# Wavelet mix kernel: start-up analysis spread over all PSUM banks, fewer scale-building copies, and a re-cut tensor-engine loop

A Trainium2 kernel in raw Bass, reviewed for correctness before it was run.

## The reference

~~~python
import numpy as np
import jax
import jax.numpy as jnp
def _softmax(x, axis=-1):
    return jax.nn.softmax(x, axis=axis)
def _gelu(x):
    return jax.nn.gelu(x, approximate=True)
def _silu(x):
    return jax.nn.silu(x)
def _sigmoid(x):
    return jax.nn.sigmoid(x)
def _layernorm(x, axis=-1, eps=1e-5):
    m = jnp.mean(x, axis=axis, keepdims=True)
    v = jnp.var(x, axis=axis, keepdims=True)
    return (x - m) / jnp.sqrt(v + eps)
def _scatter_add(tgt, idx, src, axis=0):
    return tgt.at[idx].add(src)
def _segment_sum(src, seg, n):
    return jax.ops.segment_sum(src, seg, n)
kernel_name = 'mk_conv_seq_d1_conv_nhwc64_3f3014'
def setup_inputs(seed: int = 0):
    np.random.seed(seed)
    _w = jnp.asarray
    def _rec_inputs():
        import jax
        import jax.numpy as jnp
        _gk = jax.random.key(seed)
        x = -8.161e-05 + 0.9999 * jax.random.normal(jax.random.fold_in(_gk, 1), (8, 512, 207, 64), jnp.float32)
        return x
    x = _rec_inputs()
    def _L0_conv_setup():
        import jax, jax.numpy as jnp
        import numpy as np
        from jax import lax
        _DEC_LO = np.array([-0.010597401784997278, 0.032883011666982945, 0.030841381835986965, -0.18703481171888114, -0.02798376941698385, 0.6308807679295904, 0.7148465705525415, 0.23037781330885523], dtype=np.float32)
        _DEC_HI = np.array([-0.23037781330885523, 0.7148465705525415, -0.6308807679295904, -0.02798376941698385, 0.18703481171888114, 0.030841381835986965, -0.032883011666982945, -0.010597401784997278], dtype=np.float32)
        _L = 8
        _LEVEL = 3
        _ANA_K = jnp.asarray(np.stack([_DEC_LO[::-1].copy(), _DEC_HI[::-1].copy()]))[:, None, :]
        _SYN_K = jnp.asarray(np.stack([_DEC_LO, _DEC_HI]))[None, :, :]
        def _dwt(sig):
            out = lax.conv_general_dilated(sig[:, None, :], _ANA_K, (2,), [(_L - 2, _L - 1)], dimension_numbers=('NCH', 'OIH', 'NCH'))
            return (out[:, 0], out[:, 1])
        def _idwt(ca, cd):
            lhs = jnp.stack([ca, cd], axis=1)
            out = lax.conv_general_dilated(lhs, _SYN_K, (1,), [(1, 1)], lhs_dilation=(2,), dimension_numbers=('NCH', 'OIH', 'NCH'))
            return out[:, 0]
        key = jax.random.key(seed)
        ks = jax.random.split(key, 4)
        B, T, N, D = (8, 512, 207, 64)
        x = jax.random.normal(ks[0], (B, T, N, D), dtype=jnp.float32)
        component_weights = jax.random.normal(ks[1], (_LEVEL + 1, 1, 1, D, 1), dtype=jnp.float32) * 0.2
        proj_w = jax.random.normal(ks[2], (D, D), dtype=jnp.float32) * (1.0 / np.sqrt(D).astype(np.float32))
        proj_b = jax.random.normal(ks[3], (D,), dtype=jnp.float32) * 0.01
        return {'x': x, 'component_weights': component_weights, 'proj_w': proj_w, 'proj_b': proj_b}
    _L0_conv_all = _L0_conv_setup()
    _L0_conv_in = {k: v for k, v in _L0_conv_all.items() if k in ('component_weights', 'proj_w', 'proj_b', )}
    del _L0_conv_all
    return {
        "x": x,
        "L0_conv_component_weights": _L0_conv_in["component_weights"],
        "L0_conv_proj_w": _L0_conv_in["proj_w"],
        "L0_conv_proj_b": _L0_conv_in["proj_b"],
    }
def reference(x, L0_conv_component_weights, L0_conv_proj_w, L0_conv_proj_b):
    import jax
    import jax.numpy as jnp
    def _L0_conv_ref(x, component_weights, proj_w, proj_b):
        import jax, jax.numpy as jnp
        import numpy as np
        from jax import lax
        _DEC_LO = np.array([-0.010597401784997278, 0.032883011666982945, 0.030841381835986965, -0.18703481171888114, -0.02798376941698385, 0.6308807679295904, 0.7148465705525415, 0.23037781330885523], dtype=np.float32)
        _DEC_HI = np.array([-0.23037781330885523, 0.7148465705525415, -0.6308807679295904, -0.02798376941698385, 0.18703481171888114, 0.030841381835986965, -0.032883011666982945, -0.010597401784997278], dtype=np.float32)
        _L = 8
        _LEVEL = 3
        _ANA_K = jnp.asarray(np.stack([_DEC_LO[::-1].copy(), _DEC_HI[::-1].copy()]))[:, None, :]
        _SYN_K = jnp.asarray(np.stack([_DEC_LO, _DEC_HI]))[None, :, :]
        def _dwt(sig):
            out = lax.conv_general_dilated(sig[:, None, :], _ANA_K, (2,), [(_L - 2, _L - 1)], dimension_numbers=('NCH', 'OIH', 'NCH'))
            return (out[:, 0], out[:, 1])
        def _idwt(ca, cd):
            lhs = jnp.stack([ca, cd], axis=1)
            out = lax.conv_general_dilated(lhs, _SYN_K, (1,), [(1, 1)], lhs_dilation=(2,), dimension_numbers=('NCH', 'OIH', 'NCH'))
            return out[:, 0]
        B, T, N, D = x.shape
        sig = x.transpose(0, 2, 3, 1).reshape(-1, T)
        a = sig
        details = []
        for _ in range(_LEVEL):
            a, d = _dwt(a)
            details.append(d)
        coeffs = [a] + details[::-1]
        w = component_weights.reshape(_LEVEL + 1, D)
        enh = []
        for i, c in enumerate(coeffs):
            m = c.shape[-1]
            enh.append((c.reshape(-1, D, m) * w[i][None, :, None]).reshape(-1, m))
        rec = enh[0]
        for d in enh[1:]:
            rec = _idwt(rec[:, :d.shape[-1]], d)
        Tr = rec.shape[-1]
        if Tr > T:
            rec = rec[:, :T]
        elif Tr < T:
            rec = jnp.pad(rec, ((0, 0), (0, T - Tr)))
        xr = rec.reshape(B, N, D, T).transpose(0, 3, 1, 2)
        return x + xr @ proj_w.T + proj_b
    def _gn(v, G=32, eps=1e-5):
        B_, H_, W_, C_ = v.shape
        g = v.reshape(B_, H_, W_, G, C_ // G)
        m = jnp.mean(g, axis=(1, 2, 4), keepdims=True)
        s = jnp.var(g, axis=(1, 2, 4), keepdims=True)
        return ((g - m) / jnp.sqrt(s + eps)).reshape(v.shape)
    def _ln_c(v, eps=1e-6):
        m = jnp.mean(v, axis=-1, keepdims=True)
        s = jnp.var(v, axis=-1, keepdims=True)
        return (v - m) / jnp.sqrt(s + eps)
    def _ln_t(v, eps=1e-5):
        m = jnp.mean(v, axis=-1, keepdims=True)
        s = jnp.var(v, axis=-1, keepdims=True)
        return (v - m) / jnp.sqrt(s + eps)
    def _to_tokens(v):
        B_, H_, W_, C_ = v.shape
        return v.reshape(B_, H_ * W_, C_)
    def _from_tokens(t, like):
        return t.reshape(like.shape)
    x = _L0_conv_ref(x, L0_conv_component_weights, L0_conv_proj_w, L0_conv_proj_b)
    return x
_drawn_inputs = setup_inputs
def setup_inputs(seed=0):
    import zlib
    import numpy as np
    out = dict(_drawn_inputs(seed))
    spreads = {}
    factors = {'L0_conv_proj_b': 4.73}
    for name, (base, spread) in spreads.items():
        noise = np.random.default_rng([zlib.crc32(name.encode()), seed]).standard_normal(out[name].shape)
        drawn = base * np.exp(spread * noise) if base else spread * noise
        out[name] = jnp.asarray(drawn.astype(out[name].dtype))
    for name, factor in factors.items():
        out[name] = (out[name] * factor).astype(out[name].dtype)
    return out
~~~

## The kernel before

This version passed the check below.

~~~python
import concourse.bass as bass
from concourse import mybir
from contextlib import ExitStack
import itertools
import numpy as np
BATCH, TIME, NODES, CHANNELS = 8, 512, 207, 64
LEVELS = 3
COMPONENTS = LEVELS + 1
PERIOD = 2 ** LEVELS
WINDOW = 128
WINDOWS = TIME // WINDOW
HALF = WINDOW // 2
STEP = HALF // PERIOD
CORE = [STEP, STEP, 2 * STEP, 4 * STEP]
HALO = [6, 6, 5, 3]
HALO_COLS = sum(HALO)
HALF_COLS = HALF + HALO_COLS
QUAD = 32
PART_WINDOWS = 2
PARTS = WINDOWS // PART_WINDOWS
PART_COLS = PART_WINDOWS * WINDOW + HALO_COLS
SEAM = PART_WINDOWS * WINDOW
TAIL_AT = PART_COLS + SEAM
PAIR_COLS = TAIL_AT + QUAD
PAIR = 2 * CHANNELS
PAIRS = 4
GROUP = PAIRS * PAIR
NODE_COLS = GROUP // 2
ORDER = [2, 3, 0, 1]
PLACE = [ORDER.index(w) for w in range(WINDOWS)]
UNITS = [(2, 3), (0, 1)]
LATE, EARLY = 0, 1
HIGH_AT, LOW_AT = 0, QUAD
BIAS_AT = HALO_COLS
BIAS_PARTS = 3
SLOTS = 4
SLOT_NODES = 18
SLOT_PAIRS = SLOT_NODES // 2
SLOT = SLOT_NODES * CHANNELS
SLOTS_ALL = BATCH * NODES // SLOT_NODES
TURNS = SLOTS_ALL // SLOTS
GROUPS = SLOTS * SLOT_PAIRS // PAIRS
COEF_SETS = 3
DEC_LO = np.array([-0.010597401784997278, 0.032883011666982945, 0.030841381835986965, -0.18703481171888114,
                   -0.02798376941698385, 0.6308807679295904, 0.7148465705525415, 0.23037781330885523], np.float32)
DEC_HI = np.array([-0.23037781330885523, 0.7148465705525415, -0.6308807679295904, -0.02798376941698385,
                   0.18703481171888114, 0.030841381835986965, -0.032883011666982945, -0.010597401784997278],
                  np.float32)
def level_matrices(n):
    taps = len(DEC_LO)
    m = (n + 2 * taps - 3 - taps) // 2 + 1
    ana = np.zeros((2, m, n))
    syn = np.zeros((2, n, m))
    for f, h in enumerate((DEC_LO, DEC_HI)):
        for k in range(m):
            for j in range(taps):
                t = 2 * k + j - (taps - 2)
                if 0 <= t < n:
                    ana[f, k, t] = h[taps - 1 - j]
        for t in range(n):
            for j in range(taps):
                q = t + j - 1
                if q >= 0 and q % 2 == 0 and q // 2 < m:
                    syn[f, t, q // 2] = h[j]
    return ana, syn
def half_columns(half):
    cols = []
    for i in range(COMPONENTS):
        cols += [(i, half * CORE[i] + k) for k in range(HALO[i])]
    for i in range(COMPONENTS):
        cols += [(i, half * CORE[i] + k) for k in range(HALO[i], CORE[i])]
    for i in range(COMPONENTS):
        cols += [(i, (half + 1) * CORE[i] + k) for k in range(HALO[i])]
    return cols
def constant_matrices():
    n, to_parent, from_parent = TIME, np.eye(TIME), np.eye(TIME)
    analysis, synthesis = [], []
    for _ in range(LEVELS):
        ana, syn = level_matrices(n)
        analysis.insert(0, ana[1] @ to_parent)
        synthesis.insert(0, from_parent @ syn[1])
        to_parent, from_parent = ana[0] @ to_parent, from_parent @ syn[0]
        n = ana.shape[1]
    analysis.insert(0, to_parent)
    synthesis.insert(0, from_parent)
    half = 2
    t0 = half * HALF
    a = np.zeros((HALF, HALF_COLS), np.float32)
    for c, (i, k) in enumerate(half_columns(half)):
        a[:, c] = analysis[i][k, t0:t0 + HALF]
    own = half_columns(half)[0:HALF] + half_columns(half + 1)[0:HALF]
    s = np.stack([synthesis[i][t0:t0 + WINDOW, k] for i, k in own]).astype(np.float32)
    e = np.stack([synthesis[i][t0:t0 + WINDOW, k] for i, k in half_columns(half + 1)[HALF:]]).astype(np.float32)
    edge = np.zeros((HALF, 2, WINDOW), np.float32)
    edge[HIGH_AT:HIGH_AT + HALO_COLS, 0] = e
    edge[LOW_AT:LOW_AT + HALO_COLS, 0] = e
    edge[BIAS_AT:BIAS_AT + BIAS_PARTS, 0] = 1.0
    edge[HIGH_AT:HIGH_AT + HALO_COLS, 1] = e
    return np.concatenate([a, a]), s, np.concatenate([edge, edge]).reshape(2 * HALF, 2 * WINDOW)
def component_runs():
    cols = []
    for half in range(2 * PART_WINDOWS):
        cols += [i for i, _ in half_columns(half)[0:HALF]]
    cols += [i for i, _ in half_columns(0)[HALF:]]
    first = 0
    for i, run in itertools.groupby(cols):
        n = len(list(run))
        yield first, n, i
        first += n
def wavelet_mix(nc, x, comp_w, w_t, bias, analysis_m, synthesis_m, edge_m, out):
    fp32 = mybir.dt.float32
    fp32r = mybir.dt.float32r
    ALU = mybir.AluOpType
    ACT = mybir.ActivationFunctionType
    ENG = mybir.EngineType
    def by_window(ap):
        return ap.rearrange("b (w p) n d -> b p w (n d)", p=WINDOW)
    x_view, out_view = by_window(x), by_window(out)
    with ExitStack() as ctx:
        def sb(name, shape, dtype=fp32):
            return ctx.enter_context(nc.sbuf_tensor(name, shape, dtype))
        def pb(name, shape):
            return ctx.enter_context(nc.psum_tensor(name, shape, fp32))
        def sem(name):
            return ctx.enter_context(nc.semaphore(name))
        x_sb = sb("x_sb", [WINDOW, WINDOWS, SLOTS * SLOT])
        analysis_sb = sb("analysis_sb", [WINDOW, HALF_COLS])
        synthesis_sb = sb("synthesis_sb", [WINDOW, WINDOW])
        synthesis_hi = sb("synthesis_hi", [WINDOW, WINDOW], fp32r)
        synthesis_lo = sb("synthesis_lo", [WINDOW, WINDOW], fp32r)
        edge_sb = sb("edge_sb", [2 * HALF, 2, WINDOW])
        edge_hi = sb("edge_hi", [2 * HALF, 2, WINDOW], fp32r)
        edge_lo = sb("edge_lo", [2 * HALF, WINDOW], fp32r)
        w_sb = sb("w_sb", [PAIR, PAIR])
        warm_sb = sb("warm_sb", [PAIR, PAIR])
        comp_sb = sb("comp_sb", [PAIR, COMPONENTS])
        scale_sb = sb("scale_sb", [PAIR, PARTS, PART_COLS])
        bias_sb = sb("bias_sb", [1, GROUP])
        bias_rest = sb("bias_rest", [1, GROUP])
        bias_parts = sb("bias_parts", [1, BIAS_PARTS, GROUP], fp32r)
        coefs_sb = sb("coefs_sb", [PAIR, COEF_SETS * PAIRS, PAIR_COLS])
        proj_hi = [sb(f"proj_hi{w}", [WINDOW, GROUP], fp32r) for w in range(WINDOWS)]
        proj_lo = [sb(f"proj_lo{w}", [WINDOW, GROUP], fp32r) for w in range(WINDOWS)]
        tail_sb = sb("tail_sb", [4 * QUAD, PAIRS * QUAD])
        tail_hi = sb("tail_hi", [4 * QUAD, PAIRS * QUAD], fp32r)
        tail_lo = sb("tail_lo", [4 * QUAD, PAIRS * QUAD], fp32r)
        stack_sb = [sb(f"stack_sb{u}", [2 * HALF, GROUP], fp32r) for u in range(2)]
        coefs_ps = pb("coefs_ps", [PAIR, PARTS, 512])
        proj_ps = [pb(f"proj_ps{i}", [WINDOW, 2, 512]) for i in range(2)]
        synth_ps = [pb(f"synth_ps{i}", [WINDOW, GROUP]) for i in range(2)]
        cleared = sem("cleared")
        warm_cleared = sem("warm_cleared")
        analysis_loaded = sem("analysis_loaded")
        comp_loaded = sem("comp_loaded")
        w_loaded = sem("w_loaded")
        bias_loaded = sem("bias_loaded")
        consts_loaded = sem("consts_loaded")
        scale_built = sem("scale_built")
        hi_built = sem("hi_built")
        lo_built = sem("lo_built")
        bias_split = sem("bias_split")
        rest_built = sem("rest_built")
        stacks_set = sem("stacks_set")
        first_loaded = [sem(f"first_loaded{i}") for i in range(3)]
        loaded = [sem(f"loaded{s}") for s in range(SLOTS)]
        stored = [sem(f"stored{s}") for s in range(SLOTS)]
        half_analysed = sem("half_analysed")
        analysed = sem("analysed")
        scaled = sem("scaled")
        seamed = sem("seamed")
        projected = sem("projected")
        hi_copied = sem("hi_copied")
        lo_copied = sem("lo_copied")
        turned = sem("turned")
        tail_hi_copied = sem("tail_hi_copied")
        tail_lo_copied = sem("tail_lo_copied")
        edge_moved = {w: sem(f"edge_moved{w}") for w in (1, 2, 3)}
        tail_moved = sem("tail_moved")
        half_synthesised = sem("half_synthesised")
        synthesised = sem("synthesised")
        summed = sem("summed")
        SLOT_DMAS = 2
        WARM_UP = 18
        LAST_NODES = PAIRS * 2
        FIRST_NODES = [0, 4, 10, SLOT_NODES]
        EDGE_MOVES = 2
        TAIL_MOVES = 2 * 4
        STACK_DMAS = 4 * BIAS_PARTS
        half_rows = [slice(0, HALF), slice(HALF, 2 * HALF)]
        node_rows = [slice(0, CHANNELS), slice(CHANNELS, 2 * CHANNELS)]
        def coefs_of(g, p):
            return coefs_sb[:, (g % COEF_SETS) * PAIRS + p, :]
        def own_cols(w):
            at = (w // PART_WINDOWS) * PART_COLS + (w % PART_WINDOWS) * WINDOW
            return slice(at, at + WINDOW)
        def proj_of(w):
            return proj_ps[PLACE[w] % 2]
        def build_scale(engine, part):
            for c, n, i in component_runs():
                last = engine.tensor_copy(scale_sb[:, part, c:c + n], comp_sb[:, i:i + 1].to_broadcast([PAIR, n]))
            return last
        block = ctx.enter_context(nc.Block())
        @block.sync
        def _(sp):
            def slot_views(k, view, first=0, last=SLOT_NODES):
                s = k % SLOTS
                node = k * SLOT_NODES + first
                end = k * SLOT_NODES + last
                parts = []
                while node < end:
                    b, n = node // NODES, node % NODES
                    count = min(end - node, NODES - n)
                    at = s * SLOT + (node - k * SLOT_NODES) * CHANNELS
                    parts.append((view[b, :, :, n * CHANNELS:(n + count) * CHANNELS],
                                  x_sb[:, :, at:at + count * CHANNELS]))
                    node += count
                return parts
            def halves(parts):
                if len(parts) == SLOT_DMAS:
                    return parts
                (dram, slot), = parts
                return [(dram[:, 0:2, :], slot[:, 0:2, :]), (dram[:, 2:4, :], slot[:, 2:4, :])]
            def load_slot(k):
                for dram, slot in halves(slot_views(k, x_view)):
                    sp.dma_start(slot, dram).then_inc(loaded[k % SLOTS], 16)
            def store_slot(k):
                for dram, slot in halves(slot_views(k, out_view)):
                    sp.dma_start(dram, slot).then_inc(stored[k % SLOTS], 16)
            for i in range(3):
                (dram, slot), = slot_views(0, x_view, FIRST_NODES[i], FIRST_NODES[i + 1])
                sp.dma_start(slot, dram).then_inc(first_loaded[i], 16)
            sp.wait_ge(consts_loaded, 16 * 2)
            load_slot(1)
            sp.wait_ge(rest_built, 2)
            sp.wait_ge(bias_split, 2)
            sp.wait_ge(cleared, 2)
            for u in range(2):
                for half in range(2):
                    for part in range(BIAS_PARTS):
                        row = half * HALF + BIAS_AT + part
                        sp.dma_start(stack_sb[u][row:row + 1, :].bitcast(fp32),
                                     bias_parts[:, part, :].bitcast(fp32)).then_inc(stacks_set, 16)
            for k in range(2, SLOTS - 1):
                load_slot(k)
            for k in range(SLOTS_ALL):
                turn, s = k // SLOTS, k % SLOTS
                groups = turn * GROUPS + -(-(s + 1) * SLOT_PAIRS // PAIRS)
                if k == SLOTS_ALL - 1:
                    break
                sp.wait_ge(summed, groups * WINDOWS)
                store_slot(k)
                ahead = k + SLOTS - 1
                if ahead < SLOTS_ALL:
                    if k > 0:
                        before = k - 1
                        sp.wait_ge(stored[before % SLOTS], (before // SLOTS + 1) * 16 * SLOT_DMAS)
                    load_slot(ahead)
            last_k, groups = SLOTS_ALL - 1, TURNS * GROUPS
            (dram, slot), = slot_views(last_k, out_view, 0, SLOT_NODES - LAST_NODES)
            sp.wait_ge(summed, (groups - 1) * WINDOWS)
            sp.dma_start(dram, slot).then_inc(stored[SLOTS - 1], 16)
            (dram, slot), = slot_views(last_k, out_view, SLOT_NODES - LAST_NODES, SLOT_NODES)
            for done, first in ((2, 2), (4, 0)):
                sp.wait_ge(summed, (groups - 1) * WINDOWS + done)
                sp.dma_start(dram[:, first:first + 2, :], slot[:, first:first + 2, :]).then_inc(stored[SLOTS - 1], 16)
            for s in range(SLOTS - 1):
                sp.wait_ge(stored[s], TURNS * 16 * SLOT_DMAS)
            sp.wait_ge(stored[SLOTS - 1], (TURNS - 1) * 16 * SLOT_DMAS + 16 * 3)
        @block.gpsimd
        def _(pool):
            pool.wait_ge(comp_loaded, 2 * 16)
            build_scale(nc.gpsimd, 0).then_inc(scale_built, 1)
            def add_seam(turn, g, p):
                done = (turn * GROUPS + g) * PAIRS + p
                coefs = coefs_of(g, p)
                halo, own = coefs[:, SEAM:SEAM + HALO_COLS], coefs[:, PART_COLS:PART_COLS + HALO_COLS]
                pool.wait_ge(scaled, done + 1)
                nc.gpsimd.tensor_tensor(own, halo, own, ALU.add).then_inc(seamed, 1)
            def split_tail(turn, g):
                pool.wait_ge(tail_hi_copied, turn * GROUPS + g + 1)
                nc.gpsimd.tensor_tensor(tail_lo[:, :], tail_sb[:, :], tail_hi[:, :].bitcast(fp32),
                                        ALU.subtract).then_inc(tail_lo_copied, 1)
            def turn_of(turn, last=False):
                for g in range(GROUPS):
                    def seam_ahead(p):
                        if g + 1 < GROUPS:
                            add_seam(turn, g + 1, p)
                        elif not last:
                            add_seam(turn + 1, 0, p)
                    seam_ahead(0)
                    seam_ahead(1)
                    split_tail(turn, g)
                    seam_ahead(2)
                    seam_ahead(3)
            for p in range(PAIRS):
                add_seam(0, 0, p)
            turn_of(0)
            with nc.Fori(1, TURNS - 1, engines=(ENG.Pool,), hint_back_edge=True) as turn:
                turn_of(turn)
            turn_of(TURNS - 1, last=True)
        @block.tensor
        def _(pe):
            pe.wait_ge(warm_cleared, 1)
            for _ in range(WARM_UP):
                for rows in half_rows:
                    nc.tensor.matmul(proj_ps[0][:, rows.start // HALF, 0:HALF], warm_sb[rows, :], warm_sb[rows, 0:HALF],
                                     start=True, stop=True, skip_group_check=True)
            pe.wait_ge(analysis_loaded, 16)
            def analyse_half(w, side, start, stop):
                at = (w % PART_WINDOWS) * WINDOW + side * HALF
                return lambda cols: nc.tensor.matmul(coefs_ps[:, w // PART_WINDOWS, at:at + HALF_COLS],
                                                     x_sb[half_rows[side], w, cols], analysis_sb[half_rows[side], :],
                                                     start=start, stop=stop, skip_group_check=True)
            def pair_cols(g, p):
                local = g * PAIRS + p
                return slice(local * PAIR, (local + 1) * PAIR)
            def analyse_first(turn, g, p, first):
                local = g * PAIRS + p
                slot = local // SLOT_PAIRS
                if first and slot == 0:
                    for i in range(3):
                        if 2 * local == FIRST_NODES[i]:
                            pe.wait_ge(first_loaded[i], 16)
                elif local % SLOT_PAIRS == 0:
                    before = 0 if slot == 0 else 16 * SLOT_DMAS
                    pe.wait_ge(loaded[slot], turn * (16 * SLOT_DMAS) + before)
                if not (first and local == 0):
                    pe.wait_ge(scaled, (turn * GROUPS + g) * PAIRS + p)
                cols = pair_cols(g, p)
                analyse_half(0, 0, True, False)(cols)
                analyse_half(2, 1, True, False)(cols)
                analyse_half(1, 0, False, False)(cols)
                analyse_half(3, 1, False, False)(cols).then_inc(half_analysed, 1)
            def analyse_second(turn, g, p):
                pe.wait_ge(half_analysed, (turn * GROUPS + g) * PAIRS + (p + 1))
                cols = pair_cols(g, p)
                analyse_half(2, 0, False, False)(cols)
                analyse_half(0, 1, False, False)(cols)
                analyse_half(3, 0, False, True)(cols)
                analyse_half(1, 1, False, True)(cols).then_inc(analysed, 1)
            def project(turn, g, w, pairs, first):
                group = turn * GROUPS + g
                if pairs[0] == 0:
                    if w in UNITS[LATE]:
                        if not (first and g == 0):
                            pe.wait_ge(lo_copied, group * WINDOWS + (PLACE[w] - 1))
                    else:
                        pe.wait_ge(lo_copied, group * WINDOWS + (PLACE[w] - 1))
                        if w == ORDER[3]:
                            pe.wait_ge(turned, group + 1)
                for p in pairs:
                    if w == ORDER[0]:
                        pe.wait_ge(seamed, group * PAIRS + (p + 1))
                    for node in range(2):
                        out_cols = proj_of(w)[:, node, 0:NODE_COLS].rearrange("k (h p c) -> k h p c", h=2, p=PAIRS)
                        rows = node_rows[node]
                        mm = nc.tensor.matmul(out_cols[:, :, p, :], coefs_of(g, p)[rows, own_cols(w)],
                                              w_sb[rows, rows].rearrange("k (h c) -> k h c", h=2),
                                              start=True, stop=True, skip_group_check=True)
                if pairs[-1] == PAIRS - 1 and w != ORDER[1]:
                    mm.then_inc(projected, 1)
            def project_tail(g):
                at = (g % COEF_SETS) * PAIRS
                for node in range(2):
                    rows = node_rows[node]
                    mm = nc.tensor.matmul(proj_of(ORDER[1])[:, node, NODE_COLS:NODE_COLS + PAIRS * QUAD], w_sb[rows, :],
                                          coefs_sb[rows, at:at + PAIRS, TAIL_AT:TAIL_AT + QUAD],
                                          start=True, stop=True, skip_group_check=True)
                mm.then_inc(projected, 1)
            def products(u):
                low, high = UNITS[u]
                return [(synthesis_lo, proj_hi[low], proj_hi[high]), (synthesis_hi, proj_lo[low], proj_lo[high]),
                        (synthesis_hi, proj_hi[low], proj_hi[high])]
            def synthesise_first(turn, g, u, steps, first):
                group = turn * GROUPS + g
                if steps[0] == 0:
                    pe.wait_ge(lo_copied, group * WINDOWS + (2 * u + 2))
                    if not (first and g == 0 and u == 0):
                        pe.wait_ge(summed, group * WINDOWS + 2 * u)
                for step in steps:
                    weight, low, high = products(u)[step]
                    nc.tensor.matmul(synth_ps[0][:, :], weight[half_rows[0], :], low[half_rows[0], :],
                                     start=step == 0, stop=False, skip_group_check=True)
                    mm = nc.tensor.matmul(synth_ps[1][:, :], weight[half_rows[1], :], high[half_rows[1], :],
                                          start=step == 0, stop=False, skip_group_check=True)
                if steps[-1] == 2:
                    mm.then_inc(half_synthesised, 1)
            def synthesise_second(turn, g, u):
                group = turn * GROUPS + g
                pe.wait_ge(half_synthesised, group * 2 + (u + 1))
                for weight, low, high in products(u):
                    nc.tensor.matmul(synth_ps[1][:, :], weight[half_rows[0], :], high[half_rows[0], :],
                                     start=False, stop=False, skip_group_check=True)
                    nc.tensor.matmul(synth_ps[0][:, :], weight[half_rows[1], :], low[half_rows[1], :],
                                     start=False, stop=False, skip_group_check=True)
                if u == LATE:
                    pe.wait_ge(tail_moved, (group + 1) * TAIL_MOVES)
                    pe.wait_ge(edge_moved[3], (group + 1) * EDGE_MOVES)
                else:
                    pe.wait_ge(edge_moved[2], (group + 1) * EDGE_MOVES)
                    pe.wait_ge(edge_moved[1], (group + 1) * EDGE_MOVES)
                for weight, stop in ((edge_lo[:, :], False), (edge_hi[:, 0, :], True)):
                    nc.tensor.matmul(synth_ps[1][:, :], weight[half_rows[0], :], stack_sb[u][half_rows[0], :],
                                     start=False, stop=stop, skip_group_check=True)
                    mm = nc.tensor.matmul(synth_ps[0][:, :], weight[half_rows[1], :], stack_sb[u][half_rows[1], :],
                                          start=False, stop=stop, skip_group_check=True)
                mm.then_inc(synthesised, 1)
            def turn_of(turn, first=False, last=False):
                for g in range(GROUPS):
                    start = first and g == 0
                    behind = (turn, g - 1) if g > 0 else (turn - 1, GROUPS - 1)
                    ahead = (turn, g + 1) if g + 1 < GROUPS else (turn + 1, 0)
                    early = first and g + 1 < GROUPS
                    def first_ahead(p):
                        if not (last and g + 1 == GROUPS):
                            analyse_first(*ahead, p, early)
                    def second_ahead(p):
                        if not (last and g + 1 == GROUPS):
                            analyse_second(*ahead, p)
                    if not start:
                        synthesise_second(*behind, LATE)
                    first_ahead(0)
                    project(turn, g, 2, [0, 1, 2, 3], first)
                    second_ahead(0)
                    project(turn, g, 3, [0, 1, 2, 3], first)
                    project_tail(g)
                    first_ahead(1)
                    if not start:
                        synthesise_first(*behind, EARLY, [0, 1, 2], False)
                    second_ahead(1)
                    if not start:
                        synthesise_second(*behind, EARLY)
                    first_ahead(2)
                    project(turn, g, 0, [0, 1, 2, 3], first)
                    second_ahead(2)
                    project(turn, g, 1, [0, 1, 2, 3], first)
                    if start:
                        pe.wait_ge(lo_built, 2)
                        pe.wait_ge(stacks_set, 16 * STACK_DMAS)
                    synthesise_first(turn, g, LATE, [0], first)
                    first_ahead(3)
                    synthesise_first(turn, g, LATE, [1, 2], first)
                    second_ahead(3)
            for p in range(PAIRS):
                analyse_first(0, 0, p, True)
                analyse_second(0, 0, p)
            pe.wait_ge(w_loaded, 2 * 16)
            turn_of(0, first=True)
            with nc.Fori(1, TURNS - 1, engines=(ENG.PE,), hint_back_edge=True) as turn:
                turn_of(turn)
            turn_of(TURNS - 1, last=True)
            synthesise_second(TURNS - 1, GROUPS - 1, LATE)
            synthesise_first(TURNS - 1, GROUPS - 1, EARLY, [0, 1, 2], False)
            synthesise_second(TURNS - 1, GROUPS - 1, EARLY)
        @block.scalar
        def _(act):
            act.dma_start(analysis_sb[:, :], analysis_m).then_inc(analysis_loaded, 16)
            for half in node_rows:
                act.dma_start(comp_sb[half, :], comp_w).then_inc(comp_loaded, 16)
            act.wait_ge(cleared, 1)
            for half in node_rows:
                act.dma_start(w_sb[half, half], w_t).then_inc(w_loaded, 16)
            act.dma_start(synthesis_sb[:, :], synthesis_m).then_inc(consts_loaded, 16)
            act.dma_start(edge_sb[:, :, :].rearrange("k v t -> k (v t)"), edge_m).then_inc(consts_loaded, 16)
            act.dma_start(bias_sb[:, :], bias).then_inc(bias_loaded, 16)
            act.wait_ge(consts_loaded, 16 * 2)
            nc.scalar.activation(synthesis_hi[:, :], synthesis_sb[:, :], ACT.Copy).then_inc(hi_built, 1)
            nc.scalar.activation(edge_hi[:, :, :], edge_sb[:, :, :], ACT.Copy).then_inc(hi_built, 1)
            act.wait_ge(bias_loaded, 16)
            nc.scalar.activation(bias_parts[:, 0, :], bias_sb[:, :], ACT.Copy).then_inc(bias_split, 1)
            act.wait_ge(rest_built, 1)
            nc.scalar.activation(bias_parts[:, 1, :], bias_rest[:, :], ACT.Copy).then_inc(bias_split, 1)
            def copy_high(turn, g, w, first):
                group = turn * GROUPS + g
                act.wait_ge(projected, group * WINDOWS + (PLACE[w] + 1))
                if not (first and g == 0):
                    act.wait_ge(synthesised, group * 2 + (-1 if w in UNITS[LATE] else 0))
                    if w in edge_moved:
                        act.wait_ge(edge_moved[w], group * EDGE_MOVES)
                nc.scalar.activation(proj_hi[w][:, :].rearrange("k (n c) -> k n c", n=2),
                                     proj_of(w)[:, :, 0:NODE_COLS], ACT.Copy).then_inc(hi_copied, 1)
            def copy_tail_high(turn, g, first):
                group = turn * GROUPS + g
                act.wait_ge(turned, group + 1)
                if not (first and g == 0):
                    act.wait_ge(tail_moved, group * TAIL_MOVES)
                nc.scalar.activation(tail_hi[:, :], tail_sb[:, :], ACT.Copy).then_inc(tail_hi_copied, 1)
            def move_edge(turn, g, w, u, half, first):
                group = turn * GROUPS + g
                act.wait_ge(lo_copied, group * WINDOWS + (PLACE[w] + 1))
                if not (first and g == 0):
                    act.wait_ge(synthesised, group * 2 + (u - 1))
                for at, source in ((HIGH_AT, proj_hi[w]), (LOW_AT, proj_lo[w])):
                    rows = slice(half * HALF + at, half * HALF + at + HALO_COLS)
                    nc.scalar.activation(stack_sb[u][rows, :], source[0:HALO_COLS, :].bitcast(fp32),
                                         ACT.Copy).then_inc(edge_moved[w], 1)
            def move_tail(turn, g, first):
                group = turn * GROUPS + g
                act.wait_ge(tail_hi_copied, group + 1)
                if not (first and g == 0):
                    act.wait_ge(synthesised, group * 2 - 1)
                for at, source in ((HIGH_AT, tail_hi), (LOW_AT, tail_lo)):
                    if source is tail_lo:
                        act.wait_ge(tail_lo_copied, group + 1)
                    for q in range(4):
                        cols = slice(q * PAIRS * QUAD, (q + 1) * PAIRS * QUAD)
                        nc.scalar.activation(stack_sb[LATE][at:at + HALO_COLS, cols],
                                             source[q * QUAD:q * QUAD + HALO_COLS, :].bitcast(fp32),
                                             ACT.Copy).then_inc(tail_moved, 1)
            def turn_of(turn, first=False):
                for g in range(GROUPS):
                    behind = (turn, g - 1) if g > 0 else (turn - 1, GROUPS - 1)
                    if not (first and g == 0):
                        move_edge(*behind, 2, EARLY, 0, first and g == 1)
                        move_edge(*behind, 1, EARLY, 1, first and g == 1)
                    copy_high(turn, g, 2, first)
                    copy_high(turn, g, 3, first)
                    move_edge(turn, g, 3, LATE, 1, first)
                    copy_tail_high(turn, g, first)
                    move_tail(turn, g, first)
                    copy_high(turn, g, 0, first)
                    copy_high(turn, g, 1, first)
            turn_of(0, first=True)
            with nc.Fori(1, TURNS, engines=(ENG.Activation,), hint_back_edge=True) as turn:
                turn_of(turn)
            move_edge(TURNS - 1, GROUPS - 1, 2, EARLY, 0, False)
            move_edge(TURNS - 1, GROUPS - 1, 1, EARLY, 1, False)
        @block.vector
        def _(dve):
            nc.vector.memset(warm_sb[:, :], 0.0).then_inc(warm_cleared, 1)
            nc.vector.memset(w_sb[:, :], 0.0).then_inc(cleared, 1)
            nc.vector.memset(coefs_sb[:, :, TAIL_AT + HALO_COLS:PAIR_COLS], 0.0)
            nc.vector.memset(stack_sb[0][:, :].bitcast(fp32), 0.0)
            nc.vector.memset(stack_sb[1][:, :].bitcast(fp32), 0.0).then_inc(cleared, 1)
            dve.wait_ge(comp_loaded, 2 * 16)
            build_scale(nc.vector, 1).then_inc(scale_built, 1)
            dve.wait_ge(scale_built, 2)
            def scale_pair(turn, g, p, first):
                group = turn * GROUPS + g
                dve.wait_ge(analysed, group * PAIRS + (p + 1))
                if p == 0 and not (first and g < COEF_SETS):
                    dve.wait_ge(projected, (group - COEF_SETS + 1) * WINDOWS)
                nc.vector.tensor_tensor(
                    coefs_of(g, p)[:, 0:PARTS * PART_COLS].rearrange("c (two k) -> c two k", two=PARTS),
                    coefs_ps[:, :, 0:PART_COLS], scale_sb[:, :, :], ALU.mult).then_inc(scaled, 1)
            def split_low(turn, g, w):
                dve.wait_ge(hi_copied, (turn * GROUPS + g) * WINDOWS + (PLACE[w] + 1))
                by_node = "k (n c) -> k n c"
                nc.vector.tensor_tensor(proj_lo[w][:, :].rearrange(by_node, n=2), proj_of(w)[:, :, 0:NODE_COLS],
                                        proj_hi[w][:, :].bitcast(fp32).rearrange(by_node, n=2),
                                        ALU.subtract).then_inc(lo_copied, 1)
            def turn_tail(turn, g, first):
                group = turn * GROUPS + g
                dve.wait_ge(projected, group * WINDOWS + 2)
                if not (first and g == 0):
                    dve.wait_ge(tail_lo_copied, group)
                for node in range(2):
                    rows = node_rows[node]
                    last = nc.vector.transpose(tail_sb[rows, :],
                                               proj_of(ORDER[1])[rows, node, NODE_COLS:NODE_COLS + PAIRS * QUAD])
                last.then_inc(turned, 1)
            def add_window(turn, g, w):
                group = turn * GROUPS + g
                dve.wait_ge(synthesised, group * 2 + (PLACE[w] // 2 + 1))
                cols = x_sb[:, w, g * GROUP:(g + 1) * GROUP].rearrange("t (p q c) -> t q p c", p=PAIRS, q=4)
                rec = synth_ps[PLACE[w] % 2][:, :].rearrange("t (q p c) -> t q p c", p=PAIRS, q=4)
                nc.vector.tensor_tensor(cols, rec, cols, ALU.add).then_inc(summed, 1)
            def turn_of(turn, first=False, last=False):
                for g in range(GROUPS):
                    behind = (turn, g - 1) if g > 0 else (turn - 1, GROUPS - 1)
                    ahead = (turn, g + 1) if g + 1 < GROUPS else (turn + 1, 0)
                    def scale_ahead(p):
                        if not (last and g + 1 == GROUPS):
                            scale_pair(*ahead, p, first)
                    def add_behind(w):
                        if not (first and g == 0):
                            add_window(*behind, w)
                    if not (first and g == 0):
                        split_low(*behind, 1)
                    add_behind(2)
                    add_behind(3)
                    scale_ahead(0)
                    split_low(turn, g, 2)
                    split_low(turn, g, 3)
                    scale_ahead(1)
                    turn_tail(turn, g, first)
                    add_behind(0)
                    add_behind(1)
                    scale_ahead(2)
                    split_low(turn, g, 0)
                    scale_ahead(3)
            scale_pair(0, 0, 0, True)
            dve.wait_ge(hi_built, 2)
            nc.vector.tensor_tensor(synthesis_lo[:, :], synthesis_sb[:, :], synthesis_hi[:, :].bitcast(fp32),
                                    ALU.subtract).then_inc(lo_built, 1)
            nc.vector.tensor_tensor(edge_lo[:, :], edge_sb[:, 1, :], edge_hi[:, 1, :].bitcast(fp32),
                                    ALU.subtract).then_inc(lo_built, 1)
            scale_pair(0, 0, 1, True)
            dve.wait_ge(bias_split, 1)
            nc.vector.tensor_tensor(bias_rest[:, :], bias_sb[:, :], bias_parts[:, 0, :].bitcast(fp32),
                                    ALU.subtract).then_inc(rest_built, 1)
            scale_pair(0, 0, 2, True)
            dve.wait_ge(bias_split, 2)
            nc.vector.tensor_tensor(bias_parts[:, 2, :], bias_rest[:, :], bias_parts[:, 1, :].bitcast(fp32),
                                    ALU.subtract).then_inc(rest_built, 1)
            scale_pair(0, 0, 3, True)
            turn_of(0, first=True)
            with nc.Fori(1, TURNS - 1, engines=(ENG.DVE,), hint_back_edge=True) as turn:
                turn_of(turn)
            turn_of(TURNS - 1, last=True)
            split_low(TURNS - 1, GROUPS - 1, 1)
            for w in ORDER:
                add_window(TURNS - 1, GROUPS - 1, w)
def kernel(x, L0_conv_component_weights, L0_conv_proj_w, L0_conv_proj_b):
    import concourse.bacc as bacc
    from concourse.bass_utils import run_bass_kernel_spmd
    analysis_m, synthesis_m, edge_m = constant_matrices()
    arrays = {
        "x": np.ascontiguousarray(x),
        "comp_w": np.ascontiguousarray(np.asarray(L0_conv_component_weights).reshape(COMPONENTS, CHANNELS).T),
        "w_t": np.ascontiguousarray(np.asarray(L0_conv_proj_w).T),
        "bias": np.tile(np.asarray(L0_conv_proj_b).reshape(1, 2, 1, QUAD), (2, 1, PAIRS, 1)).reshape(1, GROUP),
        "analysis_m": analysis_m,
        "synthesis_m": synthesis_m,
        "edge_m": edge_m,
    }
    nc = bacc.Bacc("TRN2", target_bir_lowering=False, num_devices=1)
    args = [nc.dram_tensor(name, a.shape, mybir.dt.from_np(a.dtype), kind="ExternalInput").ap()
            for name, a in arrays.items()]
    out = nc.dram_tensor("out", (BATCH, TIME, NODES, CHANNELS), mybir.dt.float32, kind="ExternalOutput").ap()
    wavelet_mix(nc, *args, out)
    result = run_bass_kernel_spmd(nc, [arrays], core_ids=[0])
    return result.results[0]["out"]
~~~

## The change

The change shortens the kernel's start. The four pairs of the first group are analysed into four separate pairs of PSUM banks, borrowing the projection and synthesis banks that are still idle, so the tensor engine need not wait for each scaling before it analyses the next pair. The scale table is built with strided broadcast copies that cover all four halves at once. The second half of the late synthesis moves from the head of the next group to the end of its own, and the tensor engine's loop head is placed at a chosen instruction slot.

~~~diff
--- before.py
+++ after.py
@@ -40,8 +40,9 @@
 SLOTS_ALL = BATCH * NODES // SLOT_NODES
 TURNS = SLOTS_ALL // SLOTS
 GROUPS = SLOTS * SLOT_PAIRS // PAIRS
 COEF_SETS = 3
+LOOP_SLOT = 144
 DEC_LO = np.array([-0.010597401784997278, 0.032883011666982945, 0.030841381835986965, -0.18703481171888114,
                    -0.02798376941698385, 0.6308807679295904, 0.7148465705525415, 0.23037781330885523], np.float32)
 DEC_HI = np.array([-0.23037781330885523, 0.7148465705525415, -0.6308807679295904, -0.02798376941698385,
                    0.18703481171888114, 0.030841381835986965, -0.032883011666982945, -0.010597401784997278],
@@ -97,17 +98,15 @@
     edge[BIAS_AT:BIAS_AT + BIAS_PARTS, 0] = 1.0
     edge[HIGH_AT:HIGH_AT + HALO_COLS, 1] = e
     return np.concatenate([a, a]), s, np.concatenate([edge, edge]).reshape(2 * HALF, 2 * WINDOW)
 def component_runs():
-    cols = []
-    for half in range(2 * PART_WINDOWS):
-        cols += [i for i, _ in half_columns(half)[0:HALF]]
-    cols += [i for i, _ in half_columns(0)[HALF:]]
     first = 0
-    for i, run in itertools.groupby(cols):
-        n = len(list(run))
-        yield first, n, i
-        first += n
+    for shared in (True, False):
+        for i in range(COMPONENTS):
+            n = HALO[i] if shared else CORE[i] - HALO[i]
+            if n:
+                yield first, n, i, shared
+            first += n
 def wavelet_mix(nc, x, comp_w, w_t, bias, analysis_m, synthesis_m, edge_m, out):
     fp32 = mybir.dt.float32
     fp32r = mybir.dt.float32r
     ALU = mybir.AluOpType
@@ -192,13 +191,20 @@
             return coefs_sb[:, (g % COEF_SETS) * PAIRS + p, :]
         def own_cols(w):
             at = (w // PART_WINDOWS) * PART_COLS + (w % PART_WINDOWS) * WINDOW
             return slice(at, at + WINDOW)
+        first_banks = [[coefs_ps[:, 0, :], coefs_ps[:, 1, :]], [proj_ps[0][:, 0, :], proj_ps[0][:, 1, :]],
+                       [proj_ps[1][:, 0, :], proj_ps[1][:, 1, :]], [synth_ps[0][:, :], synth_ps[1][:, :]]]
         def proj_of(w):
             return proj_ps[PLACE[w] % 2]
         def build_scale(engine, part):
-            for c, n, i in component_runs():
-                last = engine.tensor_copy(scale_sb[:, part, c:c + n], comp_sb[:, i:i + 1].to_broadcast([PAIR, n]))
+            own = scale_sb[:, part, 0:SEAM].rearrange("c (h k) -> c h k", h=2 * PART_WINDOWS)
+            for c, n, i, shared in component_runs():
+                weight = comp_sb[:, i:i + 1]
+                if shared:
+                    engine.tensor_copy(scale_sb[:, part, SEAM + c:SEAM + c + n], weight.to_broadcast([PAIR, n]))
+                last = engine.tensor_copy(own[:, :, c:c + n],
+                                          weight.unsqueeze(2).to_broadcast([PAIR, 2 * PART_WINDOWS, n]))
             return last
         block = ctx.enter_context(nc.Block())
         @block.sync
         def _(sp):
@@ -305,11 +311,12 @@
                 for rows in half_rows:
                     nc.tensor.matmul(proj_ps[0][:, rows.start // HALF, 0:HALF], warm_sb[rows, :], warm_sb[rows, 0:HALF],
                                      start=True, stop=True, skip_group_check=True)
             pe.wait_ge(analysis_loaded, 16)
-            def analyse_half(w, side, start, stop):
+            def analyse_half(w, side, start, stop, bank=None):
                 at = (w % PART_WINDOWS) * WINDOW + side * HALF
-                return lambda cols: nc.tensor.matmul(coefs_ps[:, w // PART_WINDOWS, at:at + HALF_COLS],
+                out = coefs_ps[:, w // PART_WINDOWS, :] if bank is None else bank[w // PART_WINDOWS]
+                return lambda cols: nc.tensor.matmul(out[:, at:at + HALF_COLS],
                                                      x_sb[half_rows[side], w, cols], analysis_sb[half_rows[side], :],
                                                      start=start, stop=stop, skip_group_check=True)
             def pair_cols(g, p):
                 local = g * PAIRS + p
@@ -323,22 +330,26 @@
                             pe.wait_ge(first_loaded[i], 16)
                 elif local % SLOT_PAIRS == 0:
                     before = 0 if slot == 0 else 16 * SLOT_DMAS
                     pe.wait_ge(loaded[slot], turn * (16 * SLOT_DMAS) + before)
-                if not (first and local == 0):
+                bank = None
+                if first and g == 0:
+                    bank = first_banks[p]
+                else:
                     pe.wait_ge(scaled, (turn * GROUPS + g) * PAIRS + p)
                 cols = pair_cols(g, p)
-                analyse_half(0, 0, True, False)(cols)
-                analyse_half(2, 1, True, False)(cols)
-                analyse_half(1, 0, False, False)(cols)
-                analyse_half(3, 1, False, False)(cols).then_inc(half_analysed, 1)
-            def analyse_second(turn, g, p):
+                analyse_half(0, 0, True, False, bank)(cols)
+                analyse_half(2, 1, True, False, bank)(cols)
+                analyse_half(1, 0, False, False, bank)(cols)
+                analyse_half(3, 1, False, False, bank)(cols).then_inc(half_analysed, 1)
+            def analyse_second(turn, g, p, first=False):
                 pe.wait_ge(half_analysed, (turn * GROUPS + g) * PAIRS + (p + 1))
+                bank = first_banks[p] if first and g == 0 else None
                 cols = pair_cols(g, p)
-                analyse_half(2, 0, False, False)(cols)
-                analyse_half(0, 1, False, False)(cols)
-                analyse_half(3, 0, False, True)(cols)
-                analyse_half(1, 1, False, True)(cols).then_inc(analysed, 1)
+                analyse_half(2, 0, False, False, bank)(cols)
+                analyse_half(0, 1, False, False, bank)(cols)
+                analyse_half(3, 0, False, True, bank)(cols)
+                analyse_half(1, 1, False, True, bank)(cols).then_inc(analysed, 1)
             def project(turn, g, w, pairs, first):
                 group = turn * GROUPS + g
                 if pairs[0] == 0:
                     if w in UNITS[LATE]:
@@ -416,10 +427,8 @@
                             analyse_first(*ahead, p, early)
                     def second_ahead(p):
                         if not (last and g + 1 == GROUPS):
                             analyse_second(*ahead, p)
-                    if not start:
-                        synthesise_second(*behind, LATE)
                     first_ahead(0)
                     project(turn, g, 2, [0, 1, 2, 3], first)
                     second_ahead(0)
                     project(turn, g, 3, [0, 1, 2, 3], first)
@@ -440,17 +449,18 @@
                     synthesise_first(turn, g, LATE, [0], first)
                     first_ahead(3)
                     synthesise_first(turn, g, LATE, [1, 2], first)
                     second_ahead(3)
+                    synthesise_second(turn, g, LATE)
             for p in range(PAIRS):
                 analyse_first(0, 0, p, True)
-                analyse_second(0, 0, p)
+                analyse_second(0, 0, p, True)
             pe.wait_ge(w_loaded, 2 * 16)
+            pe.wait_ge(scaled, PAIRS)
             turn_of(0, first=True)
-            with nc.Fori(1, TURNS - 1, engines=(ENG.PE,), hint_back_edge=True) as turn:
+            with nc.Fori(1, TURNS - 1, engines=(ENG.PE,), hint_back_edge=True, head_slot={ENG.PE: LOOP_SLOT}) as turn:
                 turn_of(turn)
             turn_of(TURNS - 1, last=True)
-            synthesise_second(TURNS - 1, GROUPS - 1, LATE)
             synthesise_first(TURNS - 1, GROUPS - 1, EARLY, [0, 1, 2], False)
             synthesise_second(TURNS - 1, GROUPS - 1, EARLY)
         @block.scalar
         def _(act):
@@ -539,11 +549,18 @@
                 group = turn * GROUPS + g
                 dve.wait_ge(analysed, group * PAIRS + (p + 1))
                 if p == 0 and not (first and g < COEF_SETS):
                     dve.wait_ge(projected, (group - COEF_SETS + 1) * WINDOWS)
-                nc.vector.tensor_tensor(
-                    coefs_of(g, p)[:, 0:PARTS * PART_COLS].rearrange("c (two k) -> c two k", two=PARTS),
-                    coefs_ps[:, :, 0:PART_COLS], scale_sb[:, :, :], ALU.mult).then_inc(scaled, 1)
+                coefs = coefs_of(g, p)[:, 0:PARTS * PART_COLS].rearrange("c (two k) -> c two k", two=PARTS)
+                if first and g == 0 and p == PAIRS - 1:
+                    for part in range(PARTS):
+                        last = nc.vector.tensor_tensor(coefs[:, part, :], first_banks[p][part][:, 0:PART_COLS],
+                                                       scale_sb[:, part, :], ALU.mult)
+                    last.then_inc(scaled, 1)
+                else:
+                    banks = coefs_ps if not (first and g == 0) or p == 0 else proj_ps[p - 1]
+                    nc.vector.tensor_tensor(coefs, banks[:, :, 0:PART_COLS], scale_sb[:, :, :],
+                                            ALU.mult).then_inc(scaled, 1)
             def split_low(turn, g, w):
                 dve.wait_ge(hi_copied, (turn * GROUPS + g) * WINDOWS + (PLACE[w] + 1))
                 by_node = "k (n c) -> k n c"
                 nc.vector.tensor_tensor(proj_lo[w][:, :].rearrange(by_node, n=2), proj_of(w)[:, :, 0:NODE_COLS],
~~~

## The check

The check is the build for the chip, then a run in the instruction-level simulator with its race detector on. The run must end, and the outputs must be finite and agree with the reference within bounds. The ways it can end:

A. it passes
B. a data race: two accesses to the same memory (SBUF, PSUM or DRAM) that nothing orders, a PSUM bank conflict among them
C. a semaphore race: a wait that different increments can meet, or an increment or clear that is not ordered with a wait and can change what the wait sees
D. deadlock or hang: instructions wait on each other for ever, whether the build finds the cycle, the simulator stops, or the run times out
E. NaN or inf turns up in an output or on the way
F. wrong values: finite, but they differ from the reference by more than the check allows
G. a read of memory that was never written or still holds another tile's data, or an access out of bounds
H. the build refuses the kernel: no space, an operand or instruction that the hardware rules do not allow, or a check of the builder such as low-precision accumulation
I. the chip stops the program with an error

## The review, before the run

**Scale table (safe).** `component_runs` yields offsets 0, 6, 12, 17 for the shared columns (widths 6, 6, 5, 3). It then yields 20, 22, 24, 35 (widths 2, 2, 11, 29), ending at 64. `own` is 256 columns seen as 4 × 64, and the shared runs also fill 256 to 275. The contents match the old table, and `last` is always the final copy.

**Moved synthesis (safe).** `synthesise_second(turn, g, LATE)` was the first call of the next group and is now the last of its own. The PE order is unchanged across turn boundaries and at the tail.

**Start-up banks on PE (safe).** `coefs_ps`, the two `proj_ps` and the two `synth_ps` make eight banks. Warm-up and pair 1's `analyse_first` share `proj_ps[0]` with the same row half per bank, and `analyse_second` swaps the halves only behind its `half_analysed` wait. `pe.wait_ge(scaled, PAIRS)` holds every project and synthesis write until DVE has read all four bank pairs. There is no cycle: DVE's early waits depend on ACT, Pool and loads, none of which waits for PE there, and on `analysed`, which PE raises for all four pairs before it waits for `scaled`. DVE's split pair 3 increments only on its second instruction, as `turn_tail` already does.

**Who selects the borrowed banks (least trusted).** PE uses them when `first and g == 0`. In its `turn_of` it passes `early = first and g + 1 < GROUPS`, so the look-ahead to turn 1, group 0 gets False. That analysis goes to `coefs_ps`.

DVE has no such guard. `scale_ahead` calls `scale_pair(*ahead, p, first)`. In `turn_of(0, first=True)` at g = 8, `ahead` is (1, 0) and `first` is still True. Inside `scale_pair`, `first and g == 0` therefore holds for turn 1. The old code had the same slip, but it only skipped a `projected` wait of 28, which `turn_tail(0, 7)` had already covered with its wait for 30. The new code picks operands with it:

- Pair 0 reads `coefs_ps`, which is right.
- Pair 1 waits for `analysed` 38 and reads `proj_ps[0]`. PE's next write there, `project(0, 8, 0)`, follows `first_ahead(2)`, which waits for `scaled` 38. ACT's earlier read is covered by `hi_copied` 33. This read is ordered, but it takes projection output instead of coefficients.
- Pair 2 waits for `analysed` 39 and reads `proj_ps[1]`. PE raises `analysed` to 39 in `second_ahead(2)` and goes straight into `project(0, 8, 1)`, which writes `proj_ps[1]`. Its waits are `lo_copied` ≥ 34 and `turned` ≥ 9, and DVE satisfied both before this read. PE waits for `scaled` 39 only later, in `first_ahead(3)`. The DVE read and PE write touch the same banks with nothing between them. ACT's `copy_high(0, 8, 1)` can overlap the read too.
- Pair 3 waits for `analysed` 40 and reads both `synth_ps` banks while PE enters `synthesise_second(0, 8, LATE)`, which accumulates into them.

The Trainium skill's page "PSUM — Partial Sum Buffer" says two engines on the same bank and quadrant at once collide, and that the hardware does not arbitrate. The race detector should stop at pair 2, near the end of turn 0. Without it, the first group of turn 1 would be computed from wrong coefficients. The stale bytes were all written earlier (columns 256 to 275 included), so neither NaN nor an unwritten read comes first.

**Counts.** `scaled`, `analysed` and `half_analysed` still rise once per pair, so the run would not hang.

**Builder.** `head_slot={ENG.PE: LOOP_SLOT}` and `unsqueeze(2)` rest on interfaces not shown, which leaves a small chance of refusal.

Chances: A 2%, B 79%, C 1%, D 1%, E 1%, F 10%, G 1%, H 4%, I 1%.

Forecast: B

## The result

The version failed with a data race.

~~~text
PsumBankConflict: PSUM bank conflict (core 0): DVE READ(proj_ps1) and the earlier PE WRITE(proj_ps1) both use PSUM bank 4, partitions 0-31, and nothing orders them: the earlier instruction is PE instruction #909 and engine DVE is only synchronized with PE instructions through #902. Two engines may not access one 2048-byte PSUM bank within the same 32-partition quadrant at the same time, reads included and whether or not their bytes overlap (here partitions 0-127 on PE and 0-127 on DVE): the bank is one single-ported RAM per partition and the hardware does not arbitrate. On trn2 the NEFF runs to completion and NRT reports TRAINIUM_NC_ERROR_TYPE_PSUM_COLLISION (NRT_EXEC_COMPLETED_WITH_ERR, code 1004), a colliding read can return corrupted data and a colliding Activation or DVE write is mostly dropped; measured for every pairing of a PE write, an Activation read or write and a DVE read or write in one block, clean across quadrants and across banks. Order the two with a semaphore wait, or put them on different banks. (neuron-cc's scheduler fences such pairs, in a pass concourse does not run; Tile serializes the accesses to each PSUM bank.)
Prior Instruction I-2186 :  PE Matmult out=[dt.float32@proj_ps1_set+96:[[1024, 128], [128, 2], [1, 32]]] in=[dt.float32@w_sb_set:[[128, 64], [1, 64]], dt.float32@coefs_sb_set+6332:[[6768, 64], [1, 128]]] start_tensor_calc=True stop_tensor_calc=True tile_size=(64, 128) tile_position=(0, 0) 
Current Instruction I-5915 : DVE TensorTensor wait:S[analysed]>=39 out=[dt.float32@coefs_sb_set+1128:[[6768, 128], [1, 552]]] in=[dt.float32@proj_ps1_set:[[1024, 128], [512, 2], [1, 276]], dt.float32@scale_sb_set:[[552, 128], [1, 552]]] op=AluOpType.mult  update:S[scaled]++1
~~~

## The repair

A later version passed the same check. Against the failing version:

~~~diff
--- before.py
+++ after.py
@@ -545,19 +545,19 @@
             dve.wait_ge(comp_loaded, 2 * 16)
             build_scale(nc.vector, 1).then_inc(scale_built, 1)
             dve.wait_ge(scale_built, 2)
-            def scale_pair(turn, g, p, first):
+            def scale_pair(turn, g, p, first, opening=False):
                 group = turn * GROUPS + g
                 dve.wait_ge(analysed, group * PAIRS + (p + 1))
                 if p == 0 and not (first and g < COEF_SETS):
                     dve.wait_ge(projected, (group - COEF_SETS + 1) * WINDOWS)
                 coefs = coefs_of(g, p)[:, 0:PARTS * PART_COLS].rearrange("c (two k) -> c two k", two=PARTS)
-                if first and g == 0 and p == PAIRS - 1:
+                if opening and p == PAIRS - 1:
                     for part in range(PARTS):
                         last = nc.vector.tensor_tensor(coefs[:, part, :], first_banks[p][part][:, 0:PART_COLS],
                                                        scale_sb[:, part, :], ALU.mult)
                     last.then_inc(scaled, 1)
                 else:
-                    banks = coefs_ps if not (first and g == 0) or p == 0 else proj_ps[p - 1]
+                    banks = proj_ps[p - 1] if opening and p > 0 else coefs_ps
                     nc.vector.tensor_tensor(coefs, banks[:, :, 0:PART_COLS], scale_sb[:, :, :],
                                             ALU.mult).then_inc(scaled, 1)
             def split_low(turn, g, w):
@@ -606,21 +606,21 @@
                     scale_ahead(2)
                     split_low(turn, g, 0)
                     scale_ahead(3)
-            scale_pair(0, 0, 0, True)
+            scale_pair(0, 0, 0, True, opening=True)
             dve.wait_ge(hi_built, 2)
             nc.vector.tensor_tensor(synthesis_lo[:, :], synthesis_sb[:, :], synthesis_hi[:, :].bitcast(fp32),
                                     ALU.subtract).then_inc(lo_built, 1)
             nc.vector.tensor_tensor(edge_lo[:, :], edge_sb[:, 1, :], edge_hi[:, 1, :].bitcast(fp32),
                                     ALU.subtract).then_inc(lo_built, 1)
-            scale_pair(0, 0, 1, True)
+            scale_pair(0, 0, 1, True, opening=True)
             dve.wait_ge(bias_split, 1)
             nc.vector.tensor_tensor(bias_rest[:, :], bias_sb[:, :], bias_parts[:, 0, :].bitcast(fp32),
                                     ALU.subtract).then_inc(rest_built, 1)
-            scale_pair(0, 0, 2, True)
+            scale_pair(0, 0, 2, True, opening=True)
             dve.wait_ge(bias_split, 2)
             nc.vector.tensor_tensor(bias_parts[:, 2, :], bias_rest[:, :], bias_parts[:, 1, :].bitcast(fp32),
                                     ALU.subtract).then_inc(rest_built, 1)
-            scale_pair(0, 0, 3, True)
+            scale_pair(0, 0, 3, True, opening=True)
             turn_of(0, first=True)
             with nc.Fori(1, TURNS - 1, engines=(ENG.DVE,), hint_back_edge=True) as turn:
                 turn_of(turn)
~~~

## Which parts matter

Each of these was run through the same check:

- only the part of the repair at lines 548 to 548 (from `def scale_pair(turn, g, p, first):`) of the failing version: failed with a data race, as before
- the repair without its part at lines 554 to 554 (from `if first and g == 0 and p == PAIRS - 1:`) of the failing version: failed with a data race ("PsumBankConflict: PSUM bank conflict (core 0): DVE READ(synth_ps0) and the earlier PE WRITE(synth_ps0) both use PSUM bank 6, partitions 0-31, and nothing orders them: the earlier instruction is PE instruction #934 and engine DVE is only synchronized with PE instructions through #924. Two engines may not access one 2048-byte PSUM bank within the same 32-partition quadrant at the same time, reads included and whether or not their bytes overlap (here partitions 0-127 on PE and 0-127 on DVE): the bank is one single-ported RAM per partition and the hardware d")
- the repair without its part at lines 560 to 560 (from `banks = coefs_ps if not (first and g == 0) or p == 0 else proj_ps[p - `) of the failing version: was refused by the build ("IndexError: list index out of range /   line 624, in _: turn_of(0, first=True) /   line 608, in turn_of: scale_ahead(3)")
- the repair without its part at lines 609 to 609 (from `scale_pair(0, 0, 0, True)`) of the failing version: passed the check
- the repair without its part at lines 615 to 615 (from `scale_pair(0, 0, 1, True)`) of the failing version: passed the check
- the repair without its part at lines 619 to 623 (from `scale_pair(0, 0, 2, True)`) of the failing version: passed the check

## Why

**Fault.** PE and DVE disagree about when the borrowed banks are in use. PE guards its look-ahead with `early = first and g + 1 < GROUPS`, so the analysis of turn 1, group 0 gets False and lands in `coefs_ps`. DVE has no such guard: `scale_pair(*ahead, p, first)` passes `first` unchanged. With 9 groups per turn, `turn_of(0, first=True)` at g = 8 has `ahead` equal to (1, 0), so `first and g == 0` holds again inside `scale_pair`. The line `banks = coefs_ps if not (first and g == 0) or p == 0 else proj_ps[p - 1]` then picks, for pairs 1 and 2, a projection bank holding group 8's data.

**Matching the message.** The DVE instruction waits for `analysed` >= 39, which is 9·4 + 3: group 9, pair 2. Its output starts at 1128 = 2·564, coefficient set 0, pair 2. The PE operand starts at 6332 = 11·564 + 128, which is set 2, pair 3, window 1. At this point in the order that is `project(0, 8, 1)`, whose bank is `proj_ps[1]`.

**Order of events.**
1. PE ends `second_ahead(2)`, which raises `analysed` to 39.
2. PE goes on to `project(0, 8, 1)`, which waits for `lo_copied` >= 34 and `turned` >= 9. DVE satisfied both before pair 2 in its own order.
3. DVE, released at 39, reads `proj_ps[1]` while PE may be writing it.

The instruction numbers agree. If #902 is the matmul that raises `analysed` to 39, seven matmuls later is pair 3, node 0 of that projection, which is the printed write.

**Pair 1.** It makes the same wrong choice, but `first_ahead(2)` waits for `scaled` 38 before PE writes `proj_ps[0]`. The detector let it by. Its operand is still wrong.

**What cures it.** The `opening` parameter defaults to False, so every look-ahead call reads `coefs_ps`. PE writes those banks again only after waiting on `scaled`. The edits that remove the race are the two tests, and both are needed:
- With the old test at line 554, pair 3 races on `synth_ps0`. Counting on from #909, #924 is the matmul that raises `analysed` to 40. #934 is then the last `synth_ps[0]` matmul of `synthesise_second(0, 8, LATE)`.
- With the old test at line 560, pair 3 of the look-ahead reaches `proj_ps[2]` in a list of two, hence the `IndexError`.

Line 548 alone only adds an unused parameter, and the race stays. This is a cure: DVE again reads the banks that PE wrote for that pair.

**The four opening calls.** For pair 0 the flag changes nothing, since both forms read `coefs_ps`. For pairs 1, 2 and 3 the code does need it, because PE put those pairs into `first_banks[p]`. Without it DVE would scale pair 0's analysis in their place. Yet the runs without line 615, and without lines 619 to 623, passed. Those reads are ordered, and the wrong results would touch one or two pairs of 828. Passing there shows that the check does not catch it, not that the flag is idle.

**No part in the fault.** The scale table, the moved `synthesise_second` and `head_slot` stay in the version that passed. The `projected` wait still tests `first and g < COEF_SETS` there too.

**Not settled.** How wide the check's bounds are. Whether the failing version, with three wrong pairs in turn 1, would have failed on values: not run. Whether ACT's read in `copy_high(0, 8, 1)` would also be reported: not run.

## On a chip

Yes, it would do harm. By the Trainium skill's page "PSUM — Partial Sum Buffer", such an overlap raises a collision error (status 1004) and a colliding read mostly returns wrong data. By the code, pairs 1 to 3 of turn 1, group 0 would also be scaled from projection and synthesis data even if the timing never collided.

## The review in hindsight

The forecast was right, down to the pair, the bank and the missing wait. The deciding step was following `first` through both look-aheads: PE's `early` turns False at g = 8, while "`scale_ahead` calls `scale_pair(*ahead, p, first)`" keeps it True for group 0 of turn 1.

The review then asked of pairs 1 to 3 which PE write comes next, and of pairs 1 and 2 which waits stand before it. It found pair 1 ordered and pair 2 not, and the message names pair 2. Its claim about pair 3 is borne out by the part run that failed on `synth_ps0`. Its doubt about `head_slot` and `unsqueeze(2)` came to nothing, as the passing version keeps both.

One limit shows only from the part runs. The review gave 10% to wrong values. Two runs that by the code scale one or two pairs from the wrong bank passed, so the check may not notice a few wrong pairs.

## What to carry to other kernels

When start-up code borrows buffers, check that producer and consumer choose the buffer by the same condition, and evaluate it on look-ahead calls that cross into the next turn. A `first` flag that formerly only skipped a redundant wait can become dangerous once it selects an operand. For each borrowed PSUM bank, find the next access by another engine, read or write, and the wait that holds it back. Do not take a pass as proof that every operand is right: two runs here passed though the code reads the wrong bank for one or two pairs.
